# Splitting the LSTM output gate onto its own PSUM banks and off the cell-update path, with 4-D weight layouts and a regrouped set of waits

A Trainium2 kernel in raw Bass, reviewed for correctness before it was run.

## The reference

~~~python
import numpy as np
import jax
import jax.numpy as jnp
def _softmax(x, axis=-1):
    return jax.nn.softmax(x, axis=axis)
def _gelu(x):
    return jax.nn.gelu(x, approximate=True)
def _silu(x):
    return jax.nn.silu(x)
def _sigmoid(x):
    return jax.nn.sigmoid(x)
def _layernorm(x, axis=-1, eps=1e-05):
    m = jnp.mean(x, axis=axis, keepdims=True)
    v = jnp.var(x, axis=axis, keepdims=True)
    return (x - m) / jnp.sqrt(v + eps)
def _scatter_add(tgt, idx, src, axis=0):
    return tgt.at[idx].add(src)
def _segment_sum(src, seg, n):
    return jax.ops.segment_sum(src, seg, n)
kernel_name = 'mk_cond_resid_d2_seqx_r4_1973ed'
def setup_inputs(seed: int=0):
    np.random.seed(seed)
    _w = jnp.asarray
    def _rec_inputs():
        import jax
        import jax.numpy as jnp
        _rk = jax.random.key(seed)
        x = -0.000125 + 0.9999 * jax.random.normal(jax.random.fold_in(_rk, 1), (2, 1024, 256), jnp.float32)
        _lenS = 1024 - jax.random.randint(jax.random.fold_in(_rk, 7), (2,), 0, max(1, 1024 // 4) + 1, jnp.int32)
        _lenS2 = 1024 - jax.random.randint(jax.random.fold_in(_rk, 8), (2,), 0, max(1, 1024 // 4) + 1, jnp.int32)
        cond_1024 = -0.00493535 + 1.00056 * jax.random.normal(jax.random.fold_in(_rk, 11), (2, 256), jnp.float32)
        return (x, cond_1024)
    x, cond_1024 = _rec_inputs()
    def _L0_cond_setup():
        import jax, jax.numpy as jnp
        import numpy as np
        N, T, D, H = (64, 128, 256, 256)
        def lstm_scan(x, h0, Wx, Wh, b):
            xW = jnp.einsum('ntd,dg->ntg', x, Wx) + b
            Hdim = h0.shape[1]
            c0 = jnp.zeros_like(h0)
            def step(carry, xw_t):
                prev_h, prev_c = carry
                a = xw_t + prev_h @ Wh
                i = jax.nn.sigmoid(a[:, :Hdim])
                f = jax.nn.sigmoid(a[:, Hdim:2 * Hdim])
                o = jax.nn.sigmoid(a[:, 2 * Hdim:3 * Hdim])
                g = jnp.tanh(a[:, 3 * Hdim:])
                next_c = f * prev_c + i * g
                next_h = o * jnp.tanh(next_c)
                return ((next_h, next_c), next_h)
            _, hs = jax.lax.scan(step, (h0, c0), jnp.swapaxes(xW, 0, 1))
            return jnp.swapaxes(hs, 0, 1)
        key = jax.random.key(seed)
        k1, k2, k3, k4 = jax.random.split(key, 4)
        x = jax.random.normal(k1, (N, T, D), dtype=jnp.float32)
        h0 = jax.random.normal(k2, (N, H), dtype=jnp.float32)
        Wx = jax.random.normal(k3, (D, 4 * H), dtype=jnp.float32) / np.sqrt(D)
        Wh = jax.random.normal(k4, (H, 4 * H), dtype=jnp.float32) / np.sqrt(H)
        b = jnp.zeros((4 * H,), dtype=jnp.float32)
        return {'x': x, 'h0': h0, 'Wx': Wx, 'Wh': Wh, 'b': b}
    _L0_cond_all = _L0_cond_setup()
    _L0_cond_in = {k: v for k, v in _L0_cond_all.items() if k in ('Wx', 'Wh', 'b')}
    del _L0_cond_all
    def _L1_cond_setup():
        import jax, jax.numpy as jnp
        import numpy as np
        from jax import lax
        ALPHA_LO = float(np.exp(-1.0 / 5.0))
        ALPHA_HI = float(np.exp(-1.0 / 25.0))
        THRESHOLD = 1.0
        @jax.custom_vjp
        def spike_boxcar(x):
            return (x > 0).astype(x.dtype)
        def _spike_fwd(x):
            return (spike_boxcar(x), x)
        def _spike_bwd(x, g):
            mask = ((x > -0.5) & (x <= 0.5)).astype(g.dtype)
            return (g * mask,)
        spike_boxcar.defvjp(_spike_fwd, _spike_bwd)
        key = jax.random.key(seed)
        kx, kW, kV, ka, ku, ks = jax.random.split(key, 6)
        B, T, I, H = (64, 250, 256, 256)
        x = jax.random.normal(kx, (B, T, I), dtype=jnp.float32)
        W = jax.random.normal(kW, (H, I), dtype=jnp.float32) / np.sqrt(I)
        V = jnp.linalg.qr(jax.random.normal(kV, (H, H), dtype=jnp.float32))[0]
        alpha = jax.random.uniform(ka, (H,), dtype=jnp.float32, minval=ALPHA_LO, maxval=ALPHA_HI)
        ut0 = jax.random.uniform(ku, (B, H), dtype=jnp.float32)
        st0 = jax.random.uniform(ks, (B, H), dtype=jnp.float32)
        return {'x': x, 'W': W, 'V': V, 'alpha': alpha, 'ut0': ut0, 'st0': st0}
    _L1_cond_all = _L1_cond_setup()
    _L1_cond_in = {k: v for k, v in _L1_cond_all.items() if k in ('W', 'V', 'alpha')}
    del _L1_cond_all
    return {'x': x, 'cond_1024': cond_1024, 'L0_cond_Wx': _L0_cond_in['Wx'], 'L0_cond_Wh': _L0_cond_in['Wh'], 'L0_cond_b': _L0_cond_in['b'], 'L1_cond_W': _L1_cond_in['W'], 'L1_cond_V': _L1_cond_in['V'], 'L1_cond_alpha': _L1_cond_in['alpha']}
def reference(x, cond_1024, L0_cond_Wx, L0_cond_Wh, L0_cond_b, L1_cond_W, L1_cond_V, L1_cond_alpha):
    import jax
    import jax.numpy as jnp
    def _L0_cond_ref(x, h0, Wx, Wh, b):
        import jax, jax.numpy as jnp
        import numpy as np
        N, T, D, H = (64, 128, 256, 256)
        def lstm_scan(x, h0, Wx, Wh, b):
            xW = jnp.einsum('ntd,dg->ntg', x, Wx) + b
            Hdim = h0.shape[1]
            c0 = jnp.zeros_like(h0)
            def step(carry, xw_t):
                prev_h, prev_c = carry
                a = xw_t + prev_h @ Wh
                i = jax.nn.sigmoid(a[:, :Hdim])
                f = jax.nn.sigmoid(a[:, Hdim:2 * Hdim])
                o = jax.nn.sigmoid(a[:, 2 * Hdim:3 * Hdim])
                g = jnp.tanh(a[:, 3 * Hdim:])
                next_c = f * prev_c + i * g
                next_h = o * jnp.tanh(next_c)
                return ((next_h, next_c), next_h)
            _, hs = jax.lax.scan(step, (h0, c0), jnp.swapaxes(xW, 0, 1))
            return jnp.swapaxes(hs, 0, 1)
        return lstm_scan(x, h0, Wx, Wh, b)
    def _L1_cond_ref(x, W, V, alpha, ut0, st0):
        import jax, jax.numpy as jnp
        import numpy as np
        from jax import lax
        ALPHA_LO = float(np.exp(-1.0 / 5.0))
        ALPHA_HI = float(np.exp(-1.0 / 25.0))
        THRESHOLD = 1.0
        @jax.custom_vjp
        def spike_boxcar(x):
            return (x > 0).astype(x.dtype)
        def _spike_fwd(x):
            return (spike_boxcar(x), x)
        def _spike_bwd(x, g):
            mask = ((x > -0.5) & (x <= 0.5)).astype(g.dtype)
            return (g * mask,)
        spike_boxcar.defvjp(_spike_fwd, _spike_bwd)
        Wx = jnp.einsum('bti,hi->bth', x, W)
        a = jnp.clip(alpha, ALPHA_LO, ALPHA_HI)
        H = V.shape[0]
        Vz = V * (1.0 - jnp.eye(H, dtype=V.dtype))
        def step(carry, wx_t):
            ut, st = carry
            ut = a * (ut - st) + (1.0 - a) * (wx_t + st @ Vz)
            st = spike_boxcar(ut - THRESHOLD)
            return ((ut, st), st)
        Wx_t = jnp.swapaxes(Wx, 0, 1)
        _, s = lax.scan(step, (ut0, st0), Wx_t)
        return jnp.swapaxes(s, 0, 1)
    x = x + _L0_cond_ref(x, cond_1024, L0_cond_Wx, L0_cond_Wh, L0_cond_b)
    x = x + _L1_cond_ref(x, L1_cond_W, L1_cond_V, L1_cond_alpha, cond_1024, cond_1024)
    return x
_drawn_inputs = setup_inputs
def setup_inputs(seed=0):
    import zlib
    import numpy as np
    out = dict(_drawn_inputs(seed))
    spreads = {'L0_cond_b': (0.0, 0.1)}
    factors = {'cond_1024': 8.0, 'L1_cond_W': 2.776, 'L1_cond_V': 8.0, 'L1_cond_alpha': 3.639}
    for name, (base, spread) in spreads.items():
        noise = np.random.default_rng([zlib.crc32(name.encode()), seed]).standard_normal(out[name].shape)
        drawn = base * np.exp(spread * noise) if base else spread * noise
        out[name] = jnp.asarray(drawn.astype(out[name].dtype))
    for name, factor in factors.items():
        out[name] = (out[name] * factor).astype(out[name].dtype)
    return out
~~~

## The kernel before

This version passed the check below.

~~~python
from contextlib import ExitStack
import numpy as np
import concourse.bass as bass
import concourse.mybir as mybir
F32 = mybir.dt.float32
ALU = mybir.AluOpType
ACT = mybir.ActivationFunctionType
BATCH, TIME, HID = 2, 1024, 256
C = 32
GROUPS = 4
HB = HID // GROUPS
HALVES = HB // C
GATES = 4
ZW = GATES * HB
STEPS = C // BATCH
CHUNKS = TIME // STEPS
assert STEPS == 16
KB = HALVES * BATCH
ALPHA_LO = float(np.exp(-1.0 / 5.0))
ALPHA_HI = float(np.exp(-1.0 / 25.0))
THRESHOLD = 1.0
XRAW_SLOT, XT_SLOT = 8, 12
def build(nc, x, cond, wx, wh, bias, wt, v, eye, noteye, ident, alpha_row, alpha_unit, out):
    with ExitStack() as ctx:
        def sb(name, shape):
            return ctx.enter_context(nc.sbuf_tensor(name, shape, F32))
        def bank(name):
            return ctx.enter_context(nc.psum_tensor(name, [128, 512], F32))
        def sem(name):
            return ctx.enter_context(nc.semaphore(name))
        wx_sb = sb("wx_sb", [128, HALVES, GROUPS, ZW])
        wh_sb = sb("wh_sb", [128, HALVES, GROUPS, ZW])
        bias_sb = sb("bias_sb", [128, ZW])
        wt_sb = sb("wt_sb", [128, HALVES, HID])
        v_sb = sb("v_sb", [128, HALVES, HID])
        eye_sb = sb("eye_sb", [128, HALVES, HID])
        noteye_sb = sb("noteye_sb", [128, HALVES, HID])
        ident_sb = sb("ident_sb", [128, 128])
        a_row = sb("a_row", [128, HID])
        oma_row = sb("oma_row", [128, HID])
        a_raw = sb("a_raw", [128, HALVES])
        a_unit = sb("a_unit", [128, KB])
        cond_sb = sb("cond_sb", [128, KB])
        x_row = sb("x_row", [128, HB])
        xt_next = sb("xt_next", [128, HALVES * C])
        xt_now = sb("xt_now", [128, HALVES * C])
        xw = sb("xw", [128, ZW])
        gates = sb("gates", [128, GATES * KB + KB])
        pair = sb("pair", [128, 2 * KB])
        h_first = sb("h_first", [128, KB])
        h_chunk = sb("h_chunk", [128, HALVES, STEPS, BATCH])
        h_half = sb("h_half", [128, HALVES * C])
        y_new = sb("y_new", [128, HALVES * C])
        y_old = sb("y_old", [128, HALVES * C])
        wy = sb("wy", [128, HALVES, STEPS, BATCH])
        rec = sb("rec", [128, HALVES, C])
        drive = sb("drive", [128, KB])
        decay = sb("decay", [128, KB])
        u = sb("u", [128, KB])
        spikes = sb("spikes", [128, HALVES, STEPS, BATCH])
        out_unit = sb("out_unit", [128, HALVES * C])
        out_row = sb("out_row", [128, HALVES * C])
        z_ps = [bank("z_ps0"), bank("z_ps1")]
        zt_ps = bank("zt_ps")
        xw_ps, wy_ps, rec_ps = bank("xw_ps"), bank("wy_ps"), bank("rec_ps")
        c_ps = bank("c_ps")
        c_new, c_tanh = c_ps[:, 0:KB], c_ps[:, KB:2 * KB]
        weights_in = sem("weights_in")
        setup = sem("setup")
        setup_done = sem("setup_done")
        x_in = sem("x_in")
        x_turned = sem("x_turned")
        x_kept = sem("x_kept")
        xw_summed = sem("xw_summed")
        xw_free = sem("xw_free")
        xw_ready = sem("xw_ready")
        z_ready = sem("z_ready")
        zt_ready = sem("zt_ready")
        gates_ready = sem("gates_ready")
        pair_ready = sem("pair_ready")
        c_ready = sem("c_ready")
        c_kept = sem("c_kept")
        tanh_ready = sem("tanh_ready")
        h_ready = sem("h_ready")
        h_halved = sem("h_halved")
        y_ready = sem("y_ready")
        y_kept = sem("y_kept")
        wy_summed = sem("wy_summed")
        wy_ready = sem("wy_ready")
        rec_summed = sem("rec_summed")
        rec_ready = sem("rec_ready")
        decay_ready = sem("decay_ready")
        drive_ready = sem("drive_ready")
        u_ready = sem("u_ready")
        s_ready = sem("s_ready")
        out_summed = sem("out_summed")
        out_ready = sem("out_ready")
        out_stored = sem("out_stored")
        def cols(w, k, j, n):
            return w[:, k, j, :] if len(w.shape) == 4 else w[:, k, j * n:(j + 1) * n]
        def product(ps, rows, left, w, n, start):
            for k in range(HALVES):
                for j in range(GROUPS):
                    last = nc.tensor.matmul(ps[C * j:C * j + rows, 0:n], left(k), cols(w, k, j, n),
                                            start=start and k == 0, stop=k == HALVES - 1,
                                            skip_group_check=True)
            return last
        def pe_chunk(pe, lstm, spiking, more, t0):
            for s in range(STEPS):
                t = t0 + s
                if lstm:
                    pe.wait_ge(h_ready, t + 1)
                    h = h_first if isinstance(t, int) and t == 0 else None
                    prev = (s - 1) % STEPS
                    left = (lambda k: h_first[:, BATCH * k:BATCH * (k + 1)]) if h is not None else \
                        (lambda k: h_chunk[:, k, prev, :])
                    product(z_ps[s % 2], BATCH, left, wh_sb, ZW, False).then_inc(z_ready, 1)
                if spiking:
                    vv = t - STEPS
                    pe.wait_ge(s_ready, vv + 1)
                    if isinstance(vv, int) and vv == 0:
                        left = lambda k: cond_sb[:, BATCH * k:BATCH * (k + 1)]
                    else:
                        prev_s = (s - 1) % STEPS
                        left = lambda k: spikes[:, k, prev_s, :]
                    product(rec_ps, BATCH, left, v_sb, HB, True).then_inc(rec_summed, 1)
                    if s == 0:
                        pe.wait_ge(y_ready, t)
                        product(wy_ps, C, lambda k: y_new[:, C * k:C * (k + 1)], wt_sb, HB,
                                True).then_inc(wy_summed, STEPS)
                if lstm and more and s == XT_SLOT:
                    pe.wait_ge(x_turned, t0 + 2 * STEPS)
                    product(xw_ps, C, lambda k: xt_next[:, C * k:C * (k + 1)], wx_sb, ZW,
                            True).then_inc(xw_summed, STEPS)
                if lstm and (more or s < STEPS - 1):
                    if s == STEPS - 1:
                        pe.wait_ge(xw_ready, t0 + 2 * STEPS)
                    last = pe_pick(s + 1)
                    if s == STEPS - 2:
                        last.then_inc(xw_free, STEPS)
        def pe_pick(s):
            row = BATCH * (s % STEPS)
            for j in range(GROUPS):
                last = nc.tensor.matmul(z_ps[s % 2][C * j:C * j + BATCH, 0:ZW],
                                        ident_sb[:, C * j + row:C * j + row + BATCH], xw[:, :],
                                        start=True, stop=False, skip_group_check=True)
            return last
        def dve_spike(dve, s, vv):
            dve.wait_ge(rec_summed, vv + 1)
            nc.vector.transpose(rec[:, :, :].rearrange("p k c -> p (k c)"),
                                rec_ps[:, 0:HALVES * C]).then_inc(rec_ready, 1)
            dve.wait_ge(drive_ready, vv + 1)
            dve.wait_ge(rec_ready, vv + 1)
            nc.vector.tensor_tensor(u[:, :].rearrange("p (k b) -> p k b", b=BATCH), rec[:, :, 0:BATCH],
                                    drive[:, :].rearrange("p (k b) -> p k b", b=BATCH),
                                    ALU.add).then_inc(u_ready, 1)
            dve.wait_ge(u_ready, vv + 2)
            nc.vector.tensor_scalar(spikes[:, :, s, :], u[:, :].rearrange("p (k b) -> p k b", b=BATCH),
                                    THRESHOLD, None, ALU.is_gt).then_inc(s_ready, 1)
        def dve_out(dve, step):
            dve.wait_ge(out_summed, step)
            nc.vector.transpose(out_row[:, :], out_unit[:, :]).then_inc(out_ready, STEPS)
        def dve_xw(dve, step):
            dve.wait_ge(xw_summed, step)
            nc.vector.tensor_tensor(xw[:, :], xw_ps[:, 0:ZW], bias_sb[:, :],
                                    ALU.add).then_inc(xw_ready, STEPS)
        def dve_turn_x(dve, step):
            dve.wait_ge(x_in, step)
            nc.vector.transpose(xt_next[:, :], x_row[:, :]).then_inc(x_turned, STEPS)
        def dve_lstm(dve, s, t):
            dve.wait_ge(z_ready, t + 1)
            nc.vector.transpose(zt_ps[:, 0:ZW], z_ps[s % 2][:, 0:ZW]).then_inc(zt_ready, 1)
            dve.wait_ge(c_kept, t + 1)
            dve.wait_ge(gates_ready, t + 1)
            nc.vector.scalar_tensor_tensor(out=pair[:, :], in0=gates[:, 0:2 * KB], scalar=1.0,
                                           in1=gates[:, 3 * KB:5 * KB], op0=ALU.add,
                                           op1=ALU.mult).then_inc(pair_ready, 1)
            dve.wait_ge(pair_ready, t + 1)
            for c_out, signal in ((c_new, c_ready), (gates[:, 4 * KB:5 * KB], c_kept)):
                nc.vector.scalar_tensor_tensor(out=c_out, in0=pair[:, KB:2 * KB], scalar=0.5,
                                               in1=pair[:, 0:KB], op0=ALU.mult,
                                               op1=ALU.add).then_inc(signal, 1)
            dve.wait_ge(tanh_ready, t + 1)
            nc.vector.scalar_tensor_tensor(
                out=h_chunk[:, :, s, :],
                in0=gates[:, 2 * KB:3 * KB].rearrange("p (k b) -> p k b", b=BATCH), scalar=1.0,
                in1=c_tanh.rearrange("p (k b) -> p k b", b=BATCH), op0=ALU.add,
                op1=ALU.mult).then_inc(h_ready, 1)
        def dve_chunk(dve, lstm, spiking, ending, more, t0, ready=None):
            for s in range(STEPS):
                t = t0 + s
                if spiking and s == 1:
                    dve.wait_ge(wy_summed, t0)
                    nc.vector.transpose(wy[:, :, :, :].rearrange("p k s b -> p (k s b)"),
                                        wy_ps[:, 0:HALVES * C]).then_inc(wy_ready, STEPS)
                    if ending:
                        dve.wait_ge(out_summed, t0 - STEPS)
                if (spiking and s > 0) or ending:
                    dve_spike(dve, (s - 1) % STEPS, t - STEPS - 1)
                if ending and s == 1:
                    if ready is not None:
                        dve.wait_ge(out_stored, ready)
                    dve_out(dve, t0 - STEPS)
                ending = ending and s < 1
                if lstm and more and s == XRAW_SLOT:
                    dve.wait_ge(x_kept, t0 + STEPS)
                    dve_turn_x(dve, t0 + 2 * STEPS)
                if lstm and more and s == STEPS - 1:
                    dve.wait_ge(xw_free, t0 + STEPS)
                    dve_xw(dve, t0 + 2 * STEPS)
                if lstm:
                    if s == 0 and spiking:
                        dve.wait_ge(h_halved, t0)
                    dve_lstm(dve, s, t)
        def act_chunk(act, t0):
            for s in range(STEPS):
                t = t0 + s
                act.wait_ge(zt_ready, t + 1)
                rows = zt_ps[:, 0:ZW].rearrange("p (m r) -> p m r", r=C)[:, :, 0:BATCH]
                nc.scalar.activation(gates[:, 0:GATES * KB].rearrange("p (m b) -> p m b", b=BATCH),
                                     rows, ACT.Tanh).then_inc(gates_ready, 1)
                act.wait_ge(c_ready, t + 1)
                nc.scalar.activation(c_tanh, c_new, ACT.Tanh, scale=0.5).then_inc(tanh_ready, 1)
        def pool_drive(pool, s, vv):
            pool.wait_ge(u_ready, vv + 1)
            nc.gpsimd.tensor_tensor(decay[:, :], u[:, :], a_unit[:, :], ALU.mult).then_inc(decay_ready, 1)
            pool.wait_ge(decay_ready, vv + 1)
            nc.gpsimd.tensor_tensor(drive[:, :].rearrange("p (k b) -> p k b", b=BATCH),
                                    decay[:, :].rearrange("p (k b) -> p k b", b=BATCH),
                                    wy[:, :, s, :], ALU.add).then_inc(drive_ready, 1)
        def pool_out(pool, step):
            pool.wait_ge(s_ready, step + 1)
            nc.gpsimd.tensor_tensor(out_unit[:, :], y_old[:, :],
                                    spikes[:, :, :, :].rearrange("p k s b -> p (k s b)"),
                                    ALU.add).then_inc(out_summed, STEPS)
        def pool_keep_x(pool, t0):
            pool.wait_ge(x_turned, t0 + STEPS)
            nc.gpsimd.tensor_copy(xt_now[:, :], xt_next[:, :]).then_inc(x_kept, STEPS)
        def pool_chunk(pool, lstm, ending, t0):
            pool.wait_ge(h_ready, t0 + 1)
            nc.gpsimd.tensor_scalar(h_half[:, :], h_chunk[:, :, :, :].rearrange("p k s b -> p (k s b)"),
                                    0.5, None, ALU.mult).then_inc(h_halved, STEPS)
            pool.wait_ge(h_halved, t0)
            nc.gpsimd.tensor_tensor(y_new[:, :], h_half[:, :], xt_now[:, :], ALU.add).then_inc(y_ready, STEPS)
            pool.wait_ge(y_ready, t0)
            if lstm:
                pool_keep_x(pool, t0)
            if ending:
                pool_out(pool, t0 - STEPS)
                pool.wait_ge(out_summed, t0 - STEPS)
            nc.gpsimd.tensor_copy(y_old[:, :], y_new[:, :]).then_inc(y_kept, STEPS)
            pool.wait_ge(wy_ready, t0)
            for s in range(STEPS):
                pool_drive(pool, s, t0 - STEPS + s)
        block = ctx.enter_context(nc.Block())
        @block.sync
        def _(sp):
            x_of = x.rearrange("(m p) n -> m p n", p=128)
            out_of = out.rearrange("(m p) n -> m p n", p=128)
            def load_x(m):
                sp.dma_start(x_row[:, :], x_of[m]).then_inc(x_in, 16)
            loads = ((wx_sb, wx), (wh_sb, wh), (wt_sb, wt), (v_sb, v))
            load_x(0)
            for dst, src in loads:
                sp.dma_start(dst[:], src.rearrange(
                    "p (k j n) -> p k j n", k=HALVES, j=GROUPS) if len(dst.shape) == 4 else
                    src.rearrange("p (k n) -> p k n", k=HALVES)).then_inc(weights_in, 16)
            for m in (1, 2):
                sp.wait_ge(x_turned, STEPS * m)
                load_x(m)
            with sp.Fori(2, CHUNKS - 1) as m:
                sp.wait_ge(out_ready, (m - 1) * STEPS)
                sp.dma_start(out_of[m - 2], out_row[:, :]).then_inc(out_stored, 16)
                sp.wait_ge(x_turned, (m + 1) * STEPS)
                load_x(m + 1)
            for m in range(CHUNKS - 3, CHUNKS):
                sp.wait_ge(out_ready, STEPS * (m + 1))
                sp.dma_start(out_of[m], out_row[:, :]).then_inc(out_stored, 16)
            sp.wait_ge(out_stored, 16 * CHUNKS)
        @block.gpsimd
        def _(pool):
            pool_keep_x(pool, 0)
            pool.wait_ge(x_kept, STEPS)
            pool_chunk(pool, True, False, STEPS)
            with pool.Fori(2 * STEPS, TIME, STEPS) as t0:
                pool_chunk(pool, True, True, t0)
            pool_chunk(pool, False, True, TIME)
            pool_out(pool, TIME)
        @block.scalar
        def _(act):
            for dst, src in ((bias_sb, bias), (ident_sb, ident), (eye_sb, eye), (noteye_sb, noteye),
                             (a_row, alpha_row), (a_raw, alpha_unit), (cond_sb, cond)):
                if dst is bias_sb:
                    for j in range(GROUPS):
                        act.dma_start(dst[C * j:C * (j + 1), :],
                                      src[j:j + 1, :].to_broadcast([C, ZW])).then_inc(weights_in, 16)
                elif dst is a_row:
                    act.dma_start(dst[:, :], src.to_broadcast([128, HID])).then_inc(weights_in, 16)
                elif len(dst.shape) == 3:
                    act.dma_start(dst[:], src.rearrange("p (k n) -> p k n", k=HALVES)).then_inc(weights_in, 16)
                else:
                    act.dma_start(dst[:, :], src).then_inc(weights_in, 16)
            act_chunk(act, 0)
            act_chunk(act, STEPS)
            with act.Fori(2 * STEPS, TIME, STEPS) as t0:
                act_chunk(act, t0)
        @block.vector
        def _(dve):
            n = 0
            for ps in (z_ps[0], z_ps[1], rec_ps):
                nc.vector.memset(ps[:, :], 0.0).then_inc(setup, 1)
                n += 1
            nc.vector.memset(gates[:, 4 * KB:5 * KB], 0.0).then_inc(c_kept, 1)
            dve_turn_x(dve, STEPS)
            dve.wait_ge(weights_in, 16 * 14)
            sig = 3 * HB
            for w, f_sig, f_tanh in ((wx_sb, 0.5, None), (bias_sb, 0.5, None), (wh_sb, 0.25, 0.5)):
                w3 = w[:, :, :, :].rearrange("p k j n -> p (k j) n") if len(w.shape) == 4 else w[:, :]
                part = (lambda a, b: w3[:, :, a:b]) if len(w.shape) == 4 else (lambda a, b: w3[:, a:b])
                nc.vector.tensor_scalar(part(0, sig), part(0, sig), f_sig, None, ALU.mult).then_inc(setup, 1)
                n += 1
                if f_tanh is not None:
                    nc.vector.tensor_scalar(part(sig, ZW), part(sig, ZW), f_tanh, None,
                                            ALU.mult).then_inc(setup, 1)
                    n += 1
            nc.vector.tensor_scalar(h_first[:, :], cond_sb[:, :], 2.0, None, ALU.mult).then_inc(setup, 1)
            nc.vector.tensor_copy(u[:, :], cond_sb[:, :]).then_inc(setup, 1)
            nc.vector.tensor_scalar(a_row[:, :], a_row[:, :], ALPHA_LO, ALPHA_HI, ALU.max,
                                    ALU.min).then_inc(setup, 1)
            nc.vector.tensor_scalar(
                a_unit[:, :].rearrange("p (k b) -> p k b", b=BATCH),
                a_raw[:, :].unsqueeze(2).to_broadcast([128, HALVES, BATCH]), ALPHA_LO, ALPHA_HI,
                ALU.max, ALU.min).then_inc(setup, 1)
            n += 4
            dve.wait_ge(setup, n)
            nc.vector.sem_inc(setup_done, 1)
            dve_xw(dve, STEPS)
            nc.vector.tensor_scalar(oma_row[:, :], a_row[:, :], -1.0, 1.0, ALU.mult, ALU.add).then_inc(setup, 1)
            nc.vector.tensor_tensor(v_sb[:], v_sb[:], noteye_sb[:], ALU.mult).then_inc(setup, 1)
            n += 2
            dve.wait_ge(setup, n)
            for k in range(HALVES):
                nc.vector.tensor_tensor(wt_sb[:, k, :], wt_sb[:, k, :], oma_row[:, :], ALU.mult).then_inc(setup, 1)
                nc.vector.tensor_tensor(v_sb[:, k, :], v_sb[:, k, :], oma_row[:, :], ALU.mult).then_inc(setup, 1)
                nc.vector.tensor_tensor(eye_sb[:, k, :], eye_sb[:, k, :], a_row[:, :], ALU.mult).then_inc(setup, 1)
                n += 3
            dve.wait_ge(setup, n)
            nc.vector.tensor_tensor(v_sb[:], v_sb[:], eye_sb[:], ALU.subtract).then_inc(setup, 1)
            dve.wait_ge(setup, n + 1)
            for signal in (h_ready, u_ready, s_ready):
                nc.vector.sem_inc(signal, 1)
            dve_chunk(dve, True, False, False, True, 0)
            dve_chunk(dve, True, True, False, True, STEPS)
            with dve.Fori(2 * STEPS, TIME - STEPS, STEPS) as t0:
                dve_chunk(dve, True, True, True, True, t0, t0 - 2 * STEPS)
            dve_chunk(dve, True, True, True, False, TIME - STEPS, TIME - 3 * STEPS)
            dve_chunk(dve, False, True, True, False, TIME, TIME - 2 * STEPS)
            dve_spike(dve, STEPS - 1, TIME - 1)
            dve.wait_ge(out_stored, TIME - STEPS)
            dve_out(dve, TIME)
        @block.tensor
        def _(pe):
            pe.wait_ge(setup_done, 1)
            pe.wait_ge(x_turned, STEPS)
            product(xw_ps, C, lambda k: xt_next[:, C * k:C * (k + 1)], wx_sb, ZW,
                    True).then_inc(xw_summed, STEPS)
            pe.wait_ge(xw_ready, STEPS)
            pe_pick(0)
            pe_chunk(pe, True, False, True, 0)
            pe_chunk(pe, True, True, True, STEPS)
            with pe.Fori(2 * STEPS, TIME - STEPS, STEPS) as t0:
                pe_chunk(pe, True, True, True, t0)
            pe_chunk(pe, True, True, False, TIME - STEPS)
            pe_chunk(pe, False, True, False, TIME)
def kernel(x, cond_1024, L0_cond_Wx, L0_cond_Wh, L0_cond_b, L1_cond_W, L1_cond_V, L1_cond_alpha):
    import concourse.bacc as bacc
    from concourse.bass_utils import run_bass_kernel_spmd
    def units(a):
        return a.reshape(GROUPS, HALVES, C, -1).transpose(0, 2, 1, 3).reshape(128, -1)
    def lstm_weights(w):
        return units(w.reshape(-1, GATES, GROUPS, HB).transpose(0, 2, 1, 3).reshape(HID, GROUPS * ZW))
    x, cond, wx, wh, b, w, v, alpha = (np.asarray(a) for a in (
        x, cond_1024, L0_cond_Wx, L0_cond_Wh, L0_cond_b, L1_cond_W, L1_cond_V, L1_cond_alpha))
    eye = np.eye(HID, dtype=np.float32)
    arrays = {
        "x": x.reshape(BATCH, CHUNKS, STEPS, GROUPS, HB).transpose(1, 3, 2, 0, 4).reshape(CHUNKS * 128, HB),
        "cond": units(cond.T),
        "wx": lstm_weights(wx),
        "wh": lstm_weights(wh),
        "bias": b.reshape(GATES, GROUPS, HB).transpose(1, 0, 2).reshape(GROUPS, ZW),
        "wt": units(w.T),
        "v": units(v),
        "eye": units(eye),
        "noteye": units(1.0 - eye),
        "ident": np.eye(128, dtype=np.float32),
        "alpha_row": alpha.reshape(1, HID),
        "alpha_unit": units(alpha.reshape(HID, 1)),
    }
    arrays = {name: np.ascontiguousarray(a) for name, a in arrays.items()}
    nc = bacc.Bacc("TRN2", target_bir_lowering=False, num_devices=1)
    args = {name: nc.dram_tensor(name, a.shape, F32, kind="ExternalInput").ap() for name, a in arrays.items()}
    out = nc.dram_tensor("out", (CHUNKS * 128, HB), F32, kind="ExternalOutput").ap()
    build(nc, out=out, **args)
    result = run_bass_kernel_spmd(nc, [arrays], core_ids=[0]).results[0]["out"]
    return result.reshape(CHUNKS, GROUPS, STEPS, BATCH, HB).transpose(3, 0, 2, 1, 4).reshape(BATCH, TIME, HID)
~~~

## The change

The change shortens the serial chain of each LSTM step. The gates are reordered to i, f, g, o, and the output gate gets its own accumulation banks, transpose and Tanh, so the cell update needs only the first three gates. To fit in eight PSUM banks, the transposed gates and the cell values share `unit_ps`. Two waits also move: `c_kept` goes ahead of the spike work, and `wy_ready` is taken only where `wy` is first read.

~~~diff
--- before.py
+++ after.py
@@ -10,9 +10,11 @@
 GROUPS = 4
 HB = HID // GROUPS
 HALVES = HB // C
 GATES = 4
+ORDER = [0, 1, 3, 2]
 ZW = GATES * HB
+CW = 3 * HB
 STEPS = C // BATCH
 CHUNKS = TIME // STEPS
 assert STEPS == 16
 KB = HALVES * BATCH
@@ -30,23 +32,25 @@
             return ctx.enter_context(nc.semaphore(name))
         wx_sb = sb("wx_sb", [128, HALVES, GROUPS, ZW])
         wh_sb = sb("wh_sb", [128, HALVES, GROUPS, ZW])
         bias_sb = sb("bias_sb", [128, ZW])
-        wt_sb = sb("wt_sb", [128, HALVES, HID])
-        v_sb = sb("v_sb", [128, HALVES, HID])
-        eye_sb = sb("eye_sb", [128, HALVES, HID])
-        noteye_sb = sb("noteye_sb", [128, HALVES, HID])
+        wt_sb = sb("wt_sb", [128, HALVES, GROUPS, HB])
+        v_sb = sb("v_sb", [128, HALVES, GROUPS, HB])
+        eye_sb = sb("eye_sb", [128, HALVES, GROUPS, HB])
+        noteye_sb = sb("noteye_sb", [128, HALVES, GROUPS, HB])
         ident_sb = sb("ident_sb", [128, 128])
-        a_row = sb("a_row", [128, HID])
-        oma_row = sb("oma_row", [128, HID])
+        a_row = sb("a_row", [128, GROUPS, HB])
+        oma_row = sb("oma_row", [128, GROUPS, HB])
         a_raw = sb("a_raw", [128, HALVES])
         a_unit = sb("a_unit", [128, KB])
         cond_sb = sb("cond_sb", [128, KB])
         x_row = sb("x_row", [128, HB])
         xt_next = sb("xt_next", [128, HALVES * C])
         xt_now = sb("xt_now", [128, HALVES * C])
         xw = sb("xw", [128, ZW])
-        gates = sb("gates", [128, GATES * KB + KB])
+        gates = sb("gates", [128, 4 * KB])
+        gate_o = sb("gate_o", [128, KB])
+        ot = sb("ot", [128, HALVES, C])
         pair = sb("pair", [128, 2 * KB])
         h_first = sb("h_first", [128, KB])
         h_chunk = sb("h_chunk", [128, HALVES, STEPS, BATCH])
         h_half = sb("h_half", [128, HALVES * C])
@@ -60,12 +64,13 @@
         spikes = sb("spikes", [128, HALVES, STEPS, BATCH])
         out_unit = sb("out_unit", [128, HALVES * C])
         out_row = sb("out_row", [128, HALVES * C])
         z_ps = [bank("z_ps0"), bank("z_ps1")]
-        zt_ps = bank("zt_ps")
+        o_ps = [bank("o_ps0"), bank("o_ps1")]
+        unit_ps = bank("unit_ps")
+        zt_ps = unit_ps[:, 0:CW]
         xw_ps, wy_ps, rec_ps = bank("xw_ps"), bank("wy_ps"), bank("rec_ps")
-        c_ps = bank("c_ps")
-        c_new, c_tanh = c_ps[:, 0:KB], c_ps[:, KB:2 * KB]
+        c_new, c_tanh = unit_ps[:, CW:CW + KB], unit_ps[:, CW + KB:CW + 2 * KB]
         weights_in = sem("weights_in")
         setup = sem("setup")
         setup_done = sem("setup_done")
         x_in = sem("x_in")
@@ -75,8 +80,10 @@
         xw_free = sem("xw_free")
         xw_ready = sem("xw_ready")
         z_ready = sem("z_ready")
         zt_ready = sem("zt_ready")
+        o_summed = sem("o_summed")
+        ot_ready = sem("ot_ready")
         gates_ready = sem("gates_ready")
         pair_ready = sem("pair_ready")
         c_ready = sem("c_ready")
         c_kept = sem("c_kept")
@@ -95,14 +102,12 @@
         s_ready = sem("s_ready")
         out_summed = sem("out_summed")
         out_ready = sem("out_ready")
         out_stored = sem("out_stored")
-        def cols(w, k, j, n):
-            return w[:, k, j, :] if len(w.shape) == 4 else w[:, k, j * n:(j + 1) * n]
-        def product(ps, rows, left, w, n, start):
+        def product(ps, rows, left, w, start, lo=0, hi=HB):
             for k in range(HALVES):
                 for j in range(GROUPS):
-                    last = nc.tensor.matmul(ps[C * j:C * j + rows, 0:n], left(k), cols(w, k, j, n),
+                    last = nc.tensor.matmul(ps[C * j:C * j + rows, 0:hi - lo], left(k), w[:, k, j, lo:hi],
                                             start=start and k == 0, stop=k == HALVES - 1,
                                             skip_group_check=True)
             return last
         def pe_chunk(pe, lstm, spiking, more, t0):
@@ -113,38 +118,40 @@
                     h = h_first if isinstance(t, int) and t == 0 else None
                     prev = (s - 1) % STEPS
                     left = (lambda k: h_first[:, BATCH * k:BATCH * (k + 1)]) if h is not None else \
                         (lambda k: h_chunk[:, k, prev, :])
-                    product(z_ps[s % 2], BATCH, left, wh_sb, ZW, False).then_inc(z_ready, 1)
+                    product(z_ps[s % 2], BATCH, left, wh_sb, False, 0, CW).then_inc(z_ready, 1)
+                    product(o_ps[s % 2], BATCH, left, wh_sb, False, CW, ZW).then_inc(o_summed, 1)
                 if spiking:
                     vv = t - STEPS
                     pe.wait_ge(s_ready, vv + 1)
                     if isinstance(vv, int) and vv == 0:
                         left = lambda k: cond_sb[:, BATCH * k:BATCH * (k + 1)]
                     else:
                         prev_s = (s - 1) % STEPS
                         left = lambda k: spikes[:, k, prev_s, :]
-                    product(rec_ps, BATCH, left, v_sb, HB, True).then_inc(rec_summed, 1)
+                    product(rec_ps, BATCH, left, v_sb, True).then_inc(rec_summed, 1)
                     if s == 0:
                         pe.wait_ge(y_ready, t)
-                        product(wy_ps, C, lambda k: y_new[:, C * k:C * (k + 1)], wt_sb, HB,
+                        product(wy_ps, C, lambda k: y_new[:, C * k:C * (k + 1)], wt_sb,
                                 True).then_inc(wy_summed, STEPS)
                 if lstm and more and s == XT_SLOT:
                     pe.wait_ge(x_turned, t0 + 2 * STEPS)
-                    product(xw_ps, C, lambda k: xt_next[:, C * k:C * (k + 1)], wx_sb, ZW,
-                            True).then_inc(xw_summed, STEPS)
+                    product(xw_ps, C, lambda k: xt_next[:, C * k:C * (k + 1)], wx_sb,
+                            True, 0, ZW).then_inc(xw_summed, STEPS)
                 if lstm and (more or s < STEPS - 1):
                     if s == STEPS - 1:
                         pe.wait_ge(xw_ready, t0 + 2 * STEPS)
                     last = pe_pick(s + 1)
                     if s == STEPS - 2:
                         last.then_inc(xw_free, STEPS)
         def pe_pick(s):
             row = BATCH * (s % STEPS)
-            for j in range(GROUPS):
-                last = nc.tensor.matmul(z_ps[s % 2][C * j:C * j + BATCH, 0:ZW],
-                                        ident_sb[:, C * j + row:C * j + row + BATCH], xw[:, :],
-                                        start=True, stop=False, skip_group_check=True)
+            for ps, lo, hi in ((z_ps[s % 2], 0, CW), (o_ps[s % 2], CW, ZW)):
+                for j in range(GROUPS):
+                    last = nc.tensor.matmul(ps[C * j:C * j + BATCH, 0:hi - lo],
+                                            ident_sb[:, C * j + row:C * j + row + BATCH], xw[:, lo:hi],
+                                            start=True, stop=False, skip_group_check=True)
             return last
         def dve_spike(dve, s, vv):
             dve.wait_ge(rec_summed, vv + 1)
             nc.vector.transpose(rec[:, :, :].rearrange("p k c -> p (k c)"),
@@ -168,23 +175,24 @@
             dve.wait_ge(x_in, step)
             nc.vector.transpose(xt_next[:, :], x_row[:, :]).then_inc(x_turned, STEPS)
         def dve_lstm(dve, s, t):
             dve.wait_ge(z_ready, t + 1)
-            nc.vector.transpose(zt_ps[:, 0:ZW], z_ps[s % 2][:, 0:ZW]).then_inc(zt_ready, 1)
-            dve.wait_ge(c_kept, t + 1)
+            nc.vector.transpose(zt_ps, z_ps[s % 2][:, 0:CW]).then_inc(zt_ready, 1)
+            dve.wait_ge(o_summed, t + 1)
+            nc.vector.transpose(ot[:, :, :].rearrange("p k c -> p (k c)"), o_ps[s % 2][:, 0:HB]).then_inc(ot_ready, 1)
             dve.wait_ge(gates_ready, t + 1)
             nc.vector.scalar_tensor_tensor(out=pair[:, :], in0=gates[:, 0:2 * KB], scalar=1.0,
-                                           in1=gates[:, 3 * KB:5 * KB], op0=ALU.add,
+                                           in1=gates[:, 2 * KB:4 * KB], op0=ALU.add,
                                            op1=ALU.mult).then_inc(pair_ready, 1)
             dve.wait_ge(pair_ready, t + 1)
-            for c_out, signal in ((c_new, c_ready), (gates[:, 4 * KB:5 * KB], c_kept)):
+            for c_out, signal in ((c_new, c_ready), (gates[:, 3 * KB:4 * KB], c_kept)):
                 nc.vector.scalar_tensor_tensor(out=c_out, in0=pair[:, KB:2 * KB], scalar=0.5,
                                                in1=pair[:, 0:KB], op0=ALU.mult,
                                                op1=ALU.add).then_inc(signal, 1)
             dve.wait_ge(tanh_ready, t + 1)
             nc.vector.scalar_tensor_tensor(
                 out=h_chunk[:, :, s, :],
-                in0=gates[:, 2 * KB:3 * KB].rearrange("p (k b) -> p k b", b=BATCH), scalar=1.0,
+                in0=gate_o[:, :].rearrange("p (k b) -> p k b", b=BATCH), scalar=1.0,
                 in1=c_tanh.rearrange("p (k b) -> p k b", b=BATCH), op0=ALU.add,
                 op1=ALU.mult).then_inc(h_ready, 1)
         def dve_chunk(dve, lstm, spiking, ending, more, t0, ready=None):
             for s in range(STEPS):
@@ -194,8 +202,10 @@
                     nc.vector.transpose(wy[:, :, :, :].rearrange("p k s b -> p (k s b)"),
                                         wy_ps[:, 0:HALVES * C]).then_inc(wy_ready, STEPS)
                     if ending:
                         dve.wait_ge(out_summed, t0 - STEPS)
+                if lstm:
+                    dve.wait_ge(c_kept, t + 1)
                 if (spiking and s > 0) or ending:
                     dve_spike(dve, (s - 1) % STEPS, t - STEPS - 1)
                 if ending and s == 1:
                     if ready is not None:
@@ -215,16 +225,21 @@
         def act_chunk(act, t0):
             for s in range(STEPS):
                 t = t0 + s
                 act.wait_ge(zt_ready, t + 1)
-                rows = zt_ps[:, 0:ZW].rearrange("p (m r) -> p m r", r=C)[:, :, 0:BATCH]
-                nc.scalar.activation(gates[:, 0:GATES * KB].rearrange("p (m b) -> p m b", b=BATCH),
+                rows = zt_ps.rearrange("p (m r) -> p m r", r=C)[:, :, 0:BATCH]
+                nc.scalar.activation(gates[:, 0:3 * KB].rearrange("p (m b) -> p m b", b=BATCH),
                                      rows, ACT.Tanh).then_inc(gates_ready, 1)
+                act.wait_ge(ot_ready, t + 1)
+                nc.scalar.activation(gate_o[:, :].rearrange("p (k b) -> p k b", b=BATCH),
+                                     ot[:, :, 0:BATCH], ACT.Tanh)
                 act.wait_ge(c_ready, t + 1)
                 nc.scalar.activation(c_tanh, c_new, ACT.Tanh, scale=0.5).then_inc(tanh_ready, 1)
         def pool_drive(pool, s, vv):
             pool.wait_ge(u_ready, vv + 1)
             nc.gpsimd.tensor_tensor(decay[:, :], u[:, :], a_unit[:, :], ALU.mult).then_inc(decay_ready, 1)
+            if s == 0:
+                pool.wait_ge(wy_ready, vv + STEPS)
             pool.wait_ge(decay_ready, vv + 1)
             nc.gpsimd.tensor_tensor(drive[:, :].rearrange("p (k b) -> p k b", b=BATCH),
                                     decay[:, :].rearrange("p (k b) -> p k b", b=BATCH),
                                     wy[:, :, s, :], ALU.add).then_inc(drive_ready, 1)
@@ -248,9 +263,8 @@
             if ending:
                 pool_out(pool, t0 - STEPS)
                 pool.wait_ge(out_summed, t0 - STEPS)
             nc.gpsimd.tensor_copy(y_old[:, :], y_new[:, :]).then_inc(y_kept, STEPS)
-            pool.wait_ge(wy_ready, t0)
             for s in range(STEPS):
                 pool_drive(pool, s, t0 - STEPS + s)
         block = ctx.enter_context(nc.Block())
         @block.sync
@@ -261,11 +275,10 @@
                 sp.dma_start(x_row[:, :], x_of[m]).then_inc(x_in, 16)
             loads = ((wx_sb, wx), (wh_sb, wh), (wt_sb, wt), (v_sb, v))
             load_x(0)
             for dst, src in loads:
-                sp.dma_start(dst[:], src.rearrange(
-                    "p (k j n) -> p k j n", k=HALVES, j=GROUPS) if len(dst.shape) == 4 else
-                    src.rearrange("p (k n) -> p k n", k=HALVES)).then_inc(weights_in, 16)
+                sp.dma_start(dst[:], src.rearrange("p (k j n) -> p k j n", k=HALVES,
+                                                   j=GROUPS)).then_inc(weights_in, 16)
             for m in (1, 2):
                 sp.wait_ge(x_turned, STEPS * m)
                 load_x(m)
             with sp.Fori(2, CHUNKS - 1) as m:
@@ -294,11 +307,13 @@
                     for j in range(GROUPS):
                         act.dma_start(dst[C * j:C * (j + 1), :],
                                       src[j:j + 1, :].to_broadcast([C, ZW])).then_inc(weights_in, 16)
                 elif dst is a_row:
-                    act.dma_start(dst[:, :], src.to_broadcast([128, HID])).then_inc(weights_in, 16)
-                elif len(dst.shape) == 3:
-                    act.dma_start(dst[:], src.rearrange("p (k n) -> p k n", k=HALVES)).then_inc(weights_in, 16)
+                    act.dma_start(dst[:, :, :].rearrange("p j n -> p (j n)"),
+                                  src.to_broadcast([128, HID])).then_inc(weights_in, 16)
+                elif len(dst.shape) == 4:
+                    act.dma_start(dst[:], src.rearrange("p (k j n) -> p k j n", k=HALVES,
+                                                        j=GROUPS)).then_inc(weights_in, 16)
                 else:
                     act.dma_start(dst[:, :], src).then_inc(weights_in, 16)
             act_chunk(act, 0)
             act_chunk(act, STEPS)
@@ -306,27 +321,24 @@
                 act_chunk(act, t0)
         @block.vector
         def _(dve):
             n = 0
-            for ps in (z_ps[0], z_ps[1], rec_ps):
+            for ps in (*z_ps, *o_ps, rec_ps):
                 nc.vector.memset(ps[:, :], 0.0).then_inc(setup, 1)
                 n += 1
-            nc.vector.memset(gates[:, 4 * KB:5 * KB], 0.0).then_inc(c_kept, 1)
+            nc.vector.memset(gates[:, 3 * KB:4 * KB], 0.0).then_inc(c_kept, 1)
             dve_turn_x(dve, STEPS)
             dve.wait_ge(weights_in, 16 * 14)
-            sig = 3 * HB
-            for w, f_sig, f_tanh in ((wx_sb, 0.5, None), (bias_sb, 0.5, None), (wh_sb, 0.25, 0.5)):
-                w3 = w[:, :, :, :].rearrange("p k j n -> p (k j) n") if len(w.shape) == 4 else w[:, :]
-                part = (lambda a, b: w3[:, :, a:b]) if len(w.shape) == 4 else (lambda a, b: w3[:, a:b])
-                nc.vector.tensor_scalar(part(0, sig), part(0, sig), f_sig, None, ALU.mult).then_inc(setup, 1)
-                n += 1
-                if f_tanh is not None:
-                    nc.vector.tensor_scalar(part(sig, ZW), part(sig, ZW), f_tanh, None,
-                                            ALU.mult).then_inc(setup, 1)
-                    n += 1
+            for w, f_sigmoid, f_tanh in ((bias_sb, 0.5, 1.0), (wx_sb, 0.5, 1.0), (wh_sb, 0.25, 0.5)):
+                rows = w[:, :] if w is bias_sb else w[:, :, :, :].rearrange("p k j n -> p (k j) n")
+                for lo, hi, f in ((0, 2 * HB, f_sigmoid), (2 * HB, CW, f_tanh), (CW, ZW, f_sigmoid)):
+                    if f != 1.0:
+                        part = rows[..., lo:hi]
+                        nc.vector.tensor_scalar(part, part, f, None, ALU.mult).then_inc(setup, 1)
+                        n += 1
             nc.vector.tensor_scalar(h_first[:, :], cond_sb[:, :], 2.0, None, ALU.mult).then_inc(setup, 1)
             nc.vector.tensor_copy(u[:, :], cond_sb[:, :]).then_inc(setup, 1)
-            nc.vector.tensor_scalar(a_row[:, :], a_row[:, :], ALPHA_LO, ALPHA_HI, ALU.max,
+            nc.vector.tensor_scalar(a_row[:], a_row[:], ALPHA_LO, ALPHA_HI, ALU.max,
                                     ALU.min).then_inc(setup, 1)
             nc.vector.tensor_scalar(
                 a_unit[:, :].rearrange("p (k b) -> p k b", b=BATCH),
                 a_raw[:, :].unsqueeze(2).to_broadcast([128, HALVES, BATCH]), ALPHA_LO, ALPHA_HI,
@@ -334,16 +346,16 @@
             n += 4
             dve.wait_ge(setup, n)
             nc.vector.sem_inc(setup_done, 1)
             dve_xw(dve, STEPS)
-            nc.vector.tensor_scalar(oma_row[:, :], a_row[:, :], -1.0, 1.0, ALU.mult, ALU.add).then_inc(setup, 1)
+            nc.vector.tensor_scalar(oma_row[:], a_row[:], -1.0, 1.0, ALU.mult, ALU.add).then_inc(setup, 1)
             nc.vector.tensor_tensor(v_sb[:], v_sb[:], noteye_sb[:], ALU.mult).then_inc(setup, 1)
             n += 2
             dve.wait_ge(setup, n)
             for k in range(HALVES):
-                nc.vector.tensor_tensor(wt_sb[:, k, :], wt_sb[:, k, :], oma_row[:, :], ALU.mult).then_inc(setup, 1)
-                nc.vector.tensor_tensor(v_sb[:, k, :], v_sb[:, k, :], oma_row[:, :], ALU.mult).then_inc(setup, 1)
-                nc.vector.tensor_tensor(eye_sb[:, k, :], eye_sb[:, k, :], a_row[:, :], ALU.mult).then_inc(setup, 1)
+                nc.vector.tensor_tensor(wt_sb[:, k], wt_sb[:, k], oma_row[:], ALU.mult).then_inc(setup, 1)
+                nc.vector.tensor_tensor(v_sb[:, k], v_sb[:, k], oma_row[:], ALU.mult).then_inc(setup, 1)
+                nc.vector.tensor_tensor(eye_sb[:, k], eye_sb[:, k], a_row[:], ALU.mult).then_inc(setup, 1)
                 n += 3
             dve.wait_ge(setup, n)
             nc.vector.tensor_tensor(v_sb[:], v_sb[:], eye_sb[:], ALU.subtract).then_inc(setup, 1)
             dve.wait_ge(setup, n + 1)
@@ -361,10 +373,10 @@
         @block.tensor
         def _(pe):
             pe.wait_ge(setup_done, 1)
             pe.wait_ge(x_turned, STEPS)
-            product(xw_ps, C, lambda k: xt_next[:, C * k:C * (k + 1)], wx_sb, ZW,
-                    True).then_inc(xw_summed, STEPS)
+            product(xw_ps, C, lambda k: xt_next[:, C * k:C * (k + 1)], wx_sb,
+                    True, 0, ZW).then_inc(xw_summed, STEPS)
             pe.wait_ge(xw_ready, STEPS)
             pe_pick(0)
             pe_chunk(pe, True, False, True, 0)
             pe_chunk(pe, True, True, True, STEPS)
@@ -377,18 +389,18 @@
     from concourse.bass_utils import run_bass_kernel_spmd
     def units(a):
         return a.reshape(GROUPS, HALVES, C, -1).transpose(0, 2, 1, 3).reshape(128, -1)
     def lstm_weights(w):
-        return units(w.reshape(-1, GATES, GROUPS, HB).transpose(0, 2, 1, 3).reshape(HID, GROUPS * ZW))
+        return units(w.reshape(HID, GATES, GROUPS, HB)[:, ORDER].transpose(0, 2, 1, 3).reshape(HID, -1))
     x, cond, wx, wh, b, w, v, alpha = (np.asarray(a) for a in (
         x, cond_1024, L0_cond_Wx, L0_cond_Wh, L0_cond_b, L1_cond_W, L1_cond_V, L1_cond_alpha))
     eye = np.eye(HID, dtype=np.float32)
     arrays = {
         "x": x.reshape(BATCH, CHUNKS, STEPS, GROUPS, HB).transpose(1, 3, 2, 0, 4).reshape(CHUNKS * 128, HB),
         "cond": units(cond.T),
         "wx": lstm_weights(wx),
         "wh": lstm_weights(wh),
-        "bias": b.reshape(GATES, GROUPS, HB).transpose(1, 0, 2).reshape(GROUPS, ZW),
+        "bias": b.reshape(GATES, GROUPS, HB)[ORDER].transpose(1, 0, 2).reshape(GROUPS, ZW),
         "wt": units(w.T),
         "v": units(v),
         "eye": units(eye),
         "noteye": units(1.0 - eye),
~~~

## The check

The check is the build for the chip, then a run in the instruction-level simulator with its race detector on. The run must end, and the outputs must be finite and agree with the reference within bounds. The ways it can end:

A. it passes
B. a data race: two accesses to the same memory (SBUF, PSUM or DRAM) that nothing orders, a PSUM bank conflict among them
C. a semaphore race: a wait that different increments can meet, or an increment or clear that is not ordered with a wait and can change what the wait sees
D. deadlock or hang: instructions wait on each other for ever, whether the build finds the cycle, the simulator stops, or the run times out
E. NaN or inf turns up in an output or on the way
F. wrong values: finite, but they differ from the reference by more than the check allows
G. a read of memory that was never written or still holds another tile's data, or an access out of bounds
H. the build refuses the kernel: no space, an operand or instruction that the hardware rules do not allow, or a check of the builder such as low-precision accumulation
I. the chip stops the program with an error

## The review, before the run

**`gate_o` deserves the least trust.** ACT writes it with no `then_inc`, and DVE reads it for `h_chunk` behind `dve.wait_ge(tanh_ready, t + 1)`.
- `tanh_ready` comes from the next ACT instruction. ScalarE is strict FIFO (the Trainium skill, PSUM page), so that completion covers the earlier write.
- The passing version already relied on such ordering. `y_kept` is never waited on, and `y_old` was covered by later Pool increments. `out_unit` reuse was covered by a later DVE `s_ready`.
- Overwrite: ACT's next `gate_o` write waits `ot_ready` t+2, which DVE raises after its `h_chunk` read. Safe.

**`ot`.** DVE rewrites it one step later. By then it has passed `tanh_ready`, which ACT raises after reading `ot`. Safe.

**`unit_ps`, now shared by `zt_ps`, `c_new` and `c_tanh`.** DVE and ACT must never be in this bank together.
- DVE writes zt, and ACT reads it after `zt_ready`. Meanwhile DVE only moves `o_ps` to SBUF `ot`.
- DVE writes `c_new` after `gates_ready`. ACT's concurrent `gate_o` activation is SBUF to SBUF.
- ACT reads `c_new` and writes `c_tanh` after `c_ready`. DVE's concurrent `c_kept` operation is SBUF only.
- DVE reads `c_tanh` after `tanh_ready`, while ACT is held at the next `zt_ready`.
- Strict alternation, no collision.

**`z_ps` and `o_ps`.**
- `pe_pick(s + 1)` writes the banks DVE read in step s-1. PE has passed `h_ready` t+1, and the chain `ot_ready` → ACT → `tanh_ready` → `h_ready` covers both transposes.
- The o product still reads the old h after `z_ready`, but DVE waits `o_summed` before writing `h_chunk`.
- `start=True` in each bank and quadrant precedes the accumulating products. Unwritten rows are zeroed by `for ps in (*z_ps, *o_ps, rec_ps)`, ordered through `setup_done`.
- Bank count: 2 + 2 + unit + xw + wy + rec = 8, exactly full.

**`xw`.** `pe_pick` returns the last o-bank matmul, so `xw_free` still follows every read of `xw`.

**Counts.**
- `o_summed` and `ot_ready` rise once per step against waits of t+1.
- `c_kept` is 1 from the memset plus one per step. The earlier wait, t+1 at the top of step t, needs only step t-1, so there is no cycle.
- `setup`: five memsets, then 2 + 2 + 3 scalings, then 4, and each raises `n`.
- `weights_in`: 4 loads from SP and 10 from ACT, 14 × 16. Matches.

**Pool.**
- At s = 0 the wait is `vv + STEPS` = t0, the same value as before, and it precedes the only read of `wy`.
- The earlier decay write is safe: `u_ready` vv+1 implies the previous drive, which read `decay`, has finished.
- `wy` is overwritten at s = 1 of the next chunk, after the step-0 spike has waited for the last `drive_ready`.

**Deadlock.** The o product follows the z product with no wait between. DVE raises `ot_ready` before it waits for `gates_ready`. No new cycle.

**Layout and numerics.**
- `ORDER = [0, 1, 3, 2]` gives i, f, g, o for both weights and bias.
- Scaling is 0.5 / 1 / 0.5 for `wx` and bias, and 0.25 / 0.5 / 0.25 for `wh`, which sees 2h.
- `pair` multiplies (i, f) by `gates[:, 2 * KB:4 * KB]` = (g, c). Correct.
- The transpose of 192 columns is six 32-blocks, matching `gates[:, 0:3 * KB]` as six pairs.
- The accumulation order is unchanged, so the thresholded spikes should see the same sums.

**Build.**
- `rows[..., lo:hi]` and `wt_sb[:, k]` are new index forms and should behave as in NumPy.
- `v_sb[:]` now has three free dimensions, which `tensor_tensor` allows.
- The DMA branch on `len(dst.shape) == 4` catches `eye_sb` and `noteye_sb`. `a_row` is handled before it.

Chances: A 84, B 5, C 1, D 2, E 1, F 2, G 1, H 4, I 0.

Forecast: A

## The result

The version passed the check.

## An earlier try

An earlier version of this change failed with a data race:

~~~text
PsumBankConflict: PSUM bank conflict (core 0): DVE READ(o_ps) and the earlier PE WRITE(o_ps) both use PSUM bank 2, partitions 0-31, and nothing orders them: the earlier instruction is PE instruction #37 and engine DVE is only synchronized with PE instructions through #32. Two engines may not access one 2048-byte PSUM bank within the same 32-partition quadrant at the same time, reads included and whether or not their bytes overlap (here partitions 0-1 on PE and 0-127 on DVE): the bank is one single-ported RAM per partition and the hardware does not arbitrate. On trn2 the NEFF runs to completion and NRT reports TRAINIUM_NC_ERROR_TYPE_PSUM_COLLISION (NRT_EXEC_COMPLETED_WITH_ERR, code 1004), a colliding read can return corrupted data and a colliding Activation or DVE write is mostly dropped; measured for every pairing of a PE write, an Activation read or write and a DVE read or write in one block, clean across quadrants and across banks. Order the two with a semaphore wait, or put them on different banks. (neuron-cc's scheduler fences such pairs, in a pass concourse does not run; Tile serializes the accesses to each PSUM bank.)
[cut]
~~~

From that version to this one:

~~~diff
--- before.py
+++ after.py
@@ -65,12 +65,11 @@
         out_unit = sb("out_unit", [128, HALVES * C])
         out_row = sb("out_row", [128, HALVES * C])
         z_ps = [bank("z_ps0"), bank("z_ps1")]
-        o_bank = bank("o_ps")
-        o_ps = [o_bank[:, 0:HB], o_bank[:, HB:2 * HB]]
-        zt_ps = bank("zt_ps")
+        o_ps = [bank("o_ps0"), bank("o_ps1")]
+        unit_ps = bank("unit_ps")
+        zt_ps = unit_ps[:, 0:CW]
         xw_ps, wy_ps, rec_ps = bank("xw_ps"), bank("wy_ps"), bank("rec_ps")
-        c_ps = bank("c_ps")
-        c_new, c_tanh = c_ps[:, 0:KB], c_ps[:, KB:2 * KB]
+        c_new, c_tanh = unit_ps[:, CW:CW + KB], unit_ps[:, CW + KB:CW + 2 * KB]
         weights_in = sem("weights_in")
         setup = sem("setup")
         setup_done = sem("setup_done")
@@ -177,9 +176,9 @@
             nc.vector.transpose(xt_next[:, :], x_row[:, :]).then_inc(x_turned, STEPS)
         def dve_lstm(dve, s, t):
             dve.wait_ge(z_ready, t + 1)
-            nc.vector.transpose(zt_ps[:, 0:CW], z_ps[s % 2][:, 0:CW]).then_inc(zt_ready, 1)
+            nc.vector.transpose(zt_ps, z_ps[s % 2][:, 0:CW]).then_inc(zt_ready, 1)
             dve.wait_ge(o_summed, t + 1)
-            nc.vector.transpose(ot[:, :, :].rearrange("p k c -> p (k c)"), o_ps[s % 2]).then_inc(ot_ready, 1)
+            nc.vector.transpose(ot[:, :, :].rearrange("p k c -> p (k c)"), o_ps[s % 2][:, 0:HB]).then_inc(ot_ready, 1)
             dve.wait_ge(gates_ready, t + 1)
             nc.vector.scalar_tensor_tensor(out=pair[:, :], in0=gates[:, 0:2 * KB], scalar=1.0,
                                            in1=gates[:, 2 * KB:4 * KB], op0=ALU.add,
@@ -227,7 +226,7 @@
             for s in range(STEPS):
                 t = t0 + s
                 act.wait_ge(zt_ready, t + 1)
-                rows = zt_ps[:, 0:CW].rearrange("p (m r) -> p m r", r=C)[:, :, 0:BATCH]
+                rows = zt_ps.rearrange("p (m r) -> p m r", r=C)[:, :, 0:BATCH]
                 nc.scalar.activation(gates[:, 0:3 * KB].rearrange("p (m b) -> p m b", b=BATCH),
                                      rows, ACT.Tanh).then_inc(gates_ready, 1)
                 act.wait_ge(ot_ready, t + 1)
@@ -323,7 +322,7 @@
         @block.vector
         def _(dve):
             n = 0
-            for ps in (z_ps[0], z_ps[1], o_bank, rec_ps):
+            for ps in (*z_ps, *o_ps, rec_ps):
                 nc.vector.memset(ps[:, :], 0.0).then_inc(setup, 1)
                 n += 1
             nc.vector.memset(gates[:, 3 * KB:4 * KB], 0.0).then_inc(c_kept, 1)
~~~

## Which parts matter

Each of these was run through the same check:

- the change without its part at lines 133 to 186 (from `product(xw_ps, C, lambda k: xt_next[:, C * k:C * (k + 1)], wx_sb, ZW,`) of the kernel before: was refused by the build ("IndexError: slice (Some(0), Some(256), None) for dimension 1 is out of range [0, 192] for [128, 192] /   line 320, in build: @block.vector /   line 362, in _: dve_chunk(dve, True, False, False, True, 0)")
- the change without its part at lines 265 to 338 (from `sp.dma_start(dst[:], src.rearrange(`) of the kernel before: was refused by the build ("IndexError: slice (Some(16), Some(20), None) for dimension 1 is out of range [0, 16] for [128, 16] /   line 417, in kernel: build(nc, out=out, **args) /   line 321, in build: @block.vector")
- the change without its part at lines 343 to 390 (from `nc.vector.tensor_tensor(wt_sb[:, k, :], wt_sb[:, k, :], oma_row[:, :],`) of the kernel before: read memory that it had not written, or went out of bounds ("RuntimeError: Attempt to read data for psum tensor xw_ps (id: 6) accessed memory that's partially uninitialized")

## Why

**`o_ps` is the place the earlier try decides.** After the o product of a step, PE goes on to `last = pe_pick(s + 1)`. That call writes the other o buffer while DVE transposes `o_ps[s % 2]`. Only `o_summed` for the current step lies between them, so the two instructions run unordered by design.

In the earlier try both buffers were halves of `o_bank`, and the detector stopped the run. The numbers fit. Counting matmuls from one:
- the xw product is #1-8 and `pe_pick(0)` is #9-16;
- the z and o products of step 0 end at #32, which carries `o_summed`;
- `pe_pick(1)` uses #33-36 for z, and #37 is its first o matmul, on partitions 0-1.

The message names exactly #37, #32 and partitions 0-1. Disjoint columns did not help. With `o_ps = [bank("o_ps0"), bank("o_ps1")]` the pair falls in different banks.

The same buffer is written again by the pick one step later. PE has then passed a `wait_ge(h_ready, t + 1)` that DVE raises only after its transpose.

**`unit_ps` pays for the second o bank.** Two z, two o, unit, xw, wy and rec make eight banks. Separate zt and c banks would make nine (not run). DVE and ACT must therefore take turns in `unit_ps`:
- DVE writes zt, then ACT reads it behind `zt_ready`. DVE meanwhile moves `o_ps` to `ot`, which is in SBUF.
- DVE writes `c_new` behind `gates_ready`. ACT's gate_o activation goes from SBUF to SBUF.
- ACT uses `c_new` and `c_tanh` behind `c_ready`. DVE's second update writes only `gates`.
- DVE reads `c_tanh` behind `tanh_ready`, while ACT is held at the next `zt_ready`.

Had `ot` been a PSUM tile in this bank, its write could meet ACT's zt read, since nothing orders the two (not run).

**`gate_o` has no increment of its own.** `tanh_ready` is on the next ACT instruction, and the Trainium skill's PSUM page describes the ScalarE queue as strict FIFO. The detector accepted the order.

**The moved waits keep their counts.** `c_kept` is 1 after the memset and rises once per step, so t + 1 at the top of step t asks only for step t-1. In `pool_drive`, at s = 0, `vv + STEPS` equals t0, the old value, and it still stands before the first read of `wy`.

**Numbers.** `ORDER` is applied to both weights and bias, and the scaling ranges follow i, f, g, o. `pair` then multiplies i by g and f by the kept cell. Leaving `ORDER` off the bias would give wrong values, since the bias is drawn with spread 0.1 (not run).

**Runs with a part left out.** They show that the parts depend on each other, not that the ordering holds.
- The old `zt_ps[:, 0:ZW]` overruns the 192-column view.
- The old `gates[:, 4 * KB:5 * KB]` is columns 16 to 20 of 16.
- The old call `product(xw_ps, C, ..., wx_sb, ZW, True)` binds `lo=True` and `hi=HB`. Only 63 columns of `xw_ps` are written, and `dve_xw` reads 256.

**Not settled.** No run removes one wait alone, so the separate need for `c_kept`, `wy_ready` or `ot_ready` rests on reading the code.

## On a chip

The pass leaves open whether the completion of ACT's c_tanh instruction also means that the earlier `gate_o` write has landed for DVE. The Trainium skill's VectorE page reports stale reads between two consecutive DVE operations with no semaphore, but nothing shown measures this ACT-to-DVE case. The gain in speed from the shorter chain is shown by nothing here.

## The review in hindsight

The forecast was right. The step that decided it was treating `unit_ps` by bank and walking each DVE and ACT access in turn, together with the count of eight banks.

There are two real weak points. On PE's picks into `o_ps` against DVE's transposes, the review argued only about reuse of the same buffer two picks apart. It never named the pair that nothing orders, the DVE transpose of `o_ps[s % 2]` against PE's pick into `o_ps[(s + 1) % 2]`. That pair is safe only because the buffers are separate banks, and it is the pair on which the earlier try failed.

It also offered `o_summed` as holding the write of `h_chunk` until the o product has read the old h. That order holds but is not needed. The product reads slot `(s - 1) % STEPS` or `h_first`, and the write goes to slot s, so the two do not touch the same bytes. Neither point changes the result.

## What to carry to other kernels

When a ping-pong pair of PSUM buffers lets one engine fill one side while another reads the other, check that the two sides lie in different banks. Column halves of one bank conflict when two engines touch the same 32-partition quadrant with nothing ordering them, as the earlier try shows. When buffers are merged to free a bank, list each engine's accesses to the merged bank in order and name the wait between every two that come from different engines. After changing a helper's positional parameters, recheck every call: one old call here bound silently and left most of `xw_ps` unwritten.
